# A change to a kernel

A Trainium2 kernel in Tile. Each change is traced through the code before it is run; then its result is given, and at the end why.

## The inputs

From the reference program:

~~~python
kernel_name = 'mk_adj_preln_d2_adj_1024_c7a37e'
def setup_inputs(seed: int = 0):
    np.random.seed(seed)
    _w = jnp.asarray
    def _rec_inputs():
        import jax
        import jax.numpy as jnp
        _gk = jax.random.key(seed)
        x = 7.22e-05 + 1 * jax.random.normal(jax.random.fold_in(_gk, 1), (2708, 1024), jnp.float32)
        _w = (1.0 + jnp.arange(2708, dtype=jnp.float32)) ** -0.5
        _w = _w / _w.mean()
        _pij = jnp.clip(0.0118168 * _w[:, None] * _w[None, :], 0.0, 1.0)
        _a = jax.random.uniform(jax.random.fold_in(_gk, 2), (2708, 2708)) < _pij
        adj = _a.astype(jnp.int32)
        return x, adj
    x, adj = _rec_inputs()
    def _L0_gnn_setup():
        import jax, jax.numpy as jnp
        import numpy as np
        N, D, O = (8192, 1024, 1024)
        key = jax.random.key(seed)
        ks = jax.random.split(key, 6)
        s = 1.0 / np.sqrt(D)
        x = jax.random.normal(ks[0], (N, D), dtype=jnp.float32)
        adj = jax.random.randint(ks[1], (N, N), 0, 2, dtype=jnp.int32)
        Wf = jax.random.normal(ks[2], (D, D), dtype=jnp.float32) * s
        Wg = jax.random.normal(ks[3], (D, D), dtype=jnp.float32) * s
        W = jax.random.normal(ks[4], (D, O), dtype=jnp.float32) * s
        bf = jnp.zeros((D,), dtype=jnp.float32)
        bg = jnp.zeros((D,), dtype=jnp.float32)
        bW = jnp.zeros((O,), dtype=jnp.float32)
        return {'x': x, 'adj': adj, 'Wf': Wf, 'bf': bf, 'Wg': Wg, 'bg': bg, 'W': W, 'bW': bW}
    _L0_gnn_all = _L0_gnn_setup()
    _L0_gnn_in = {k: v for k, v in _L0_gnn_all.items() if k in ('Wf', 'bf', 'Wg', 'bg', 'W', 'bW', )}
    del _L0_gnn_all
    def _L1_gnn_setup():
        import jax, jax.numpy as jnp
        import numpy as np
        N = 8192
        F_IN = 1024
        F_OUT = 1024
        ALPHA = 0.2
        NEG_INF = -9000000000000000.0
        key = jax.random.key(seed)
        k0, k1, k2, k3, k4 = jax.random.split(key, 5)
        input = jax.random.normal(k0, (N, F_IN), dtype=jnp.float32)
        W = jax.random.normal(k1, (F_IN, F_OUT), dtype=jnp.float32) * np.sqrt(2.0 / (F_IN + F_OUT)).astype(np.float32)
        a1 = jax.random.normal(k2, (F_OUT, 1), dtype=jnp.float32) * 0.05
        a2 = jax.random.normal(k3, (F_OUT, 1), dtype=jnp.float32) * 0.05
        adj = jax.random.randint(k4, (N, N), 0, 2, dtype=jnp.int32)
        return {'input': input, 'adj': adj, 'W': W, 'a1': a1, 'a2': a2}
    _L1_gnn_all = _L1_gnn_setup()
    _L1_gnn_in = {k: v for k, v in _L1_gnn_all.items() if k in ('W', 'a1', 'a2', )}
    del _L1_gnn_all
    return {
        "x": x,
        "adj": adj,
        "L0_gnn_Wf": _L0_gnn_in["Wf"],
        "L0_gnn_bf": _L0_gnn_in["bf"],
        "L0_gnn_Wg": _L0_gnn_in["Wg"],
        "L0_gnn_bg": _L0_gnn_in["bg"],
        "L0_gnn_W": _L0_gnn_in["W"],
        "L0_gnn_bW": _L0_gnn_in["bW"],
        "L1_gnn_W": _L1_gnn_in["W"],
        "L1_gnn_a1": _L1_gnn_in["a1"],
        "L1_gnn_a2": _L1_gnn_in["a2"],
    }
~~~

## The kernel

This version passes the check below. Parts that the changes do not touch are left out, as marked.

~~~python
from contextlib import ExitStack
import concourse.bass as bass
import concourse.tile as tile
from concourse import mybir
from concourse.masks import make_identity
from concourse._compat import with_exitstack
FP = mybir.dt.float32
BF = mybir.dt.bfloat16
I32 = mybir.dt.int32
AF = mybir.ActivationFunctionType
OP = mybir.AluOpType
AX = mybir.AxisListType
# ... lines 13 to 15 left out
P = 128
W = 512
B32 = 32
M1, M5, M6, M7, M3, M2, M4 = range(7)
BY_SCORES = (M1, M6, M5, M2, M7, M3, M4)
# ... lines 21 to 31 left out
        self.tc, self.nc, self.hold = tc, tc.nc, ()
# ... lines 33 to 51 left out
):
    nc = InOrder(tc)
    N, D = x.shape
    NC = D // P
    NH = NC // 2
    NP = N // W
    NM = P // 2
    NY = N - NP * W - P
    assert NP == 5 and 0 < NY <= B32 and NY % 2 == 0
    width = [W + NM, W + NM, W + NY, W, W]
    base = [sum(width[:p]) for p in range(NP)]
    F = W // P
    MONO, TINY = F * NP, F * NP + 1
    NT = TINY + 1
# ... lines 66 to 69 left out
    places.append([(slice(0, NM), base[0] + W), (slice(NM, P), base[1] + W)])
    places.append([(slice(B32 * g, B32 * g + NY), base[2] + W) for g in range(P // B32)])
    pieces = [[(t, P) for t in full(p)] + ([(MONO, NM), (MONO, NM), (TINY, NY)][p:p + 1] if p < 3 else [])
              for p in range(NP)]
    first_col = [sum(len(q) for q in pieces[:p]) for p in range(NP)]
    NCOL = sum(len(q) for q in pieces)
    HALF = first_col[1] + F
    col_of = {t: first_col[p] + i for p in reversed(range(NP)) for i, (t, _) in enumerate(pieces[p])}
    pairs = [(t, t + 1) for t in range(0, MONO, 2)]
    NQ = len(pairs)
    pair_of = {t: (t // 2, t % 2) for t in range(MONO)}
    LEFT = NQ
    units = pairs + [(MONO, TINY)]
# ... lines 83 to 91 stand in the diff
    dram = ctx.enter_context(tc.tile_pool(name="dram", bufs=1, space=bass.MemoryType.DRAM))
    def slot(name, shape=(P, WX), dt=FP):
        return slots.tile(list(shape), dt, tag="slot", name=name)
    def stream(name, shape=(P, D), dt=FP):
        return strm.tile(list(shape), dt, tag="strm", name=name)
    def in_16(o, i):
        n = o.shape[0]
        k = n // 16 * 16
        return [(o, i)] if n in (k, 1) or not k or i.shape[0] != n else [(o[:k], i[:k]), (o[k:], i[k:])]
    def load(o, i):
        for a, b in in_16(o, i):
            tc.keep_in_program_order(nc.sync.dma_start(a, b))
    def store(o, i):
        for a, b in in_16(o, i):
            nc.gpsimd.dma_start(a, b)
    def bank(name, shape=(P, W), dt=FP):
        return psum.tile(list(shape), dt, tag="bank", name=name)
    def both(name):
        return [gts.tile([P, NH * WX], FP, tag=f"gt{e}", name=f"{name}{e}") for e in range(2)]
    hs_d = [dram.tile([P, 8, NH, P], FP, name=f"hs_d{q}") for q in range(NQ)]
    NK = NQ // 2
    WH = W // 2
    hr_d = [dram.tile([P, 7, 2, 2, NK, WH], FP, name=f"hr{l}_d") for l in range(2)]
    hs2_d = [dram.tile([P, 7, 4, NK, WH], FP, name=f"hs2{l}_d") for l in range(2)]
    def rows_at(l, m, q):
        return hr_d[l][:, m, :, q % 2, q // 2]
    def as_blocks(t):
        return t.rearrange("p m (h c) -> p m h c", h=2) if len(t.shape) == 3 else t.rearrange("p (h c) -> p h c", h=2)
    hsl_d = dram.tile([P, 2, NH, P], FP, name="hsl_d")
    hgl_d = [dram.tile([P, 2, W + P], FP, name=f"hgl{l}_d") for l in range(2)]
    md_d = dram.tile([P, 7, NH, W], FP, name="md_d")
    wt_d = [dram.tile([P, 4, NH, W], FP, name=f"wt{l}_d") for l in range(2)]
    mk_d = [dram.tile([P, NQ + 1, 2, width[p]], BF, name=f"mk_d{p}") for p in range(NP)]
    r_d = [dram.tile([1, WX], FP, name=f"r_d{p}") for p in range(NP)]
    x1_d = [dram.tile([P if t < TINY else NY, D], FP, name=f"x1_d{t}") for t in range(NT)]
    ident = consts.tile([P, P], FP, name="ident")
    make_identity(nc, ident)
    eps = consts.tile([P, 1], FP, name="eps")
    nc.vector.memset(eps, EPS)
    ones = consts.tile([P, P], FP, name="ones")
    nc.vector.memset(ones, 1.0)
    tinyT = consts.tile([P, 2, NH, B32], FP, name="tinyT")
    carry = consts.tile([P, 2, NH, P], FP, name="carry")
    flip = [0]
    def copy(o, i):
        flip[0] ^= 1
        (nc.vector.tensor_copy if flip[0] else nc.scalar.copy)(o, i)
    later, credit = [], [0.0]
    ahead = [5]
    def put(us, go, fetch=None, takes_psum=False, ready=None):
        later.append([us, fetch, go, takes_psum, ready])
    def one():
        for it in later[:ahead[0]]:
            if it[1]:
                it[1]()
                it[1] = None
        us, _, go = later.pop(0)[:3]
        go()
        return us
    def behind(us, psum_free=False):
        credit[0] = min(credit[0] + us, 2 * us)
        while later and credit[0] > 0 and (psum_free or not later[0][3]) and (not later[0][4] or later[0][4]()):
            credit[0] -= one()
    def flush():
        while later:
            one()
    wab = [consts.tile([P, D], FP, name=f"wab{k}") for k in range(2)]
    def row_to_all(v, t):
        load(t, bass.AP(tensor=v.tensor, offset=v.offset, ap=[[0, P], [1, D]]))
        return t
    junk = consts.tile([P, W], BF, name="junk")
    def dot(o, a, b, more=0.0):
# ... lines 164 to 172 left out
    def spread(o, cols):
        at = 0
# ... lines 175 to 183 left out
    def columns_to_row(row, p, col):
        k = len(pieces[p])
        nc.gpsimd.dma_start(row[0:1, :W].rearrange("o (i p) -> p (o i)", p=P), col[:, :F])
        if k > F:
            n = pieces[p][F][1]
            nc.gpsimd.dma_start(row[0:1, W:W + n].rearrange("o n -> n o"), col[:n, F:k])
    def row_on_all(o, row, p, by=load):
        by(o[:, :width[p]], row[0:1, :width[p]].to_broadcast([P, width[p]]))
    def add(o, a, b):
        nc.vector.tensor_tensor(o, a, b, OP.add)
    def sub(o, a, b):
        nc.vector.tensor_tensor(o, a, b, OP.subtract)
# ... lines 196 to 216 left out
    def normalize(t, into=None):
        n = t[0].shape[0]
        if id(t) not in of_rows:
            moments(t)
        mv, rs = of_rows.pop(id(t))
        nc.vector.reciprocal(rs[:n, :1], rs[:n, :1])
        nc.vector.tensor_scalar(rs[:n, 1:], mv[:n, :1], rs[:n, :1], -1.0, op0=OP.mult, op1=OP.mult)
        for e in range(2):
            nc.scalar.activation((into or t)[e], t[e], AF.Relu, bias=rs[:n, 1:], scale=rs[:n, :1])
    def left_h(l, hm, ht):
        for e in range(2):
            store(hgl_d[l][:, e, :W], hm[e])
            for d in range(NH):
                g = slice(B32 * d, B32 * (d + 1))
                store(hgl_d[l][g, e, W:], ht[e][g, d * P:(d + 1) * P])
    def pair_h(l, q, ha, hb):
        n = P
        on = nc.vector
        if q >= NQ - F // 2:
            s1, s2, s3, s4 = (slot(f"g{i}")[:, :W] for i in range(4))
            for m, h in ((M1, ha[0]), (M2, hb[0]), (M4, hb[1])):
                store(rows_at(l, m, q), as_blocks(h))
            on.tensor_tensor(s1, ha[1], hb[1], OP.add)
            on.tensor_tensor(s2, s1, ha[0], OP.subtract)
            for m, h in ((M5, s1), (M6, s2)):
                store(rows_at(l, m, q), as_blocks(h))
            def rest():
                on.tensor_tensor(s4, hb[0], s2, OP.subtract)
                on.tensor_tensor(s3, ha[0], ha[1], OP.subtract)
                for m, h in ((M3, s4), (M7, s3)):
                    store(rows_at(l, m, q), as_blocks(h))
# ... lines 248 to 262 left out
    def sums_h():
# ... lines 264 to 271 left out
        def second(q, two):
            (a0, a1), (b0, b1) = ((t[:, 0], t[:, 1]) for t in two)
            sub(a0, b1, a0)
            sub(b0, b0, a0)
            store(rows_at(0, slice(M6, M7 + 1), q), as_blocks(two[0]))
            store(rows_at(0, M3, q), as_blocks(b0))
            store(rows_at(0, M5, q), as_blocks(b1))
            summed[0] += 1
        for q in range(NQ):
            two = []
            put(1.4, lambda q=q, two=two: first(q, two), lambda q=q, two=two: fetch(q, two))
            put(1.4, lambda q=q, two=two: second(q, two))
    BY_QUARTERS = (M2, M6, M7, M3, M4)
    made_quarters = {}
    def put_quarters(l, m, k):
        two = []
        def fetch():
            two.append(stream("hq", (P, 4, WH)))
            load(two[0], hr_d[l][:, m, :, :, k].rearrange("p h f c -> p (h f) c"))
        def go():
            a11, a12, a21, a22 = (two[0][:, i] for i in range(4))
            o = stream("hq2", (P, 4, WH))
            s1, s2, s3, s4 = (o[:, i] for i in range(4))
            add(s1, a21, a22)
            sub(s2, s1, a11)
            sub(s3, a11, a21)
            sub(s4, a12, s2)
            store(hs2_d[l][:, m, :, k], o)
            made_quarters[l, m] = made_quarters.get((l, m), 0) + 1
        put(1.7, go, fetch)
    def quarters_until(l, m):
        while made_quarters.get((l, m), 0) < NK:
            one()
# ... lines 305 to 307 left out
    r_ = consts.tile([P, NCOL], FP, name="r")
# ... lines 309 to 311 left out
        xs, hT = {}, {}
# ... lines 313 to 432 left out
        ps = bank("M_ps")
# ... lines 434 to 451 left out
    first_h = both("hT")
# ... lines 453 to 460 left out
    nc.hold = ("vector", "scalar")
# ... lines 462 to 486 left out
    while not turned_tiles.issuperset(t for t, _ in pieces[0]):
        one()
    picks = []
    for name, gs in (("pick_lo", (0, 1)), ("pick_hi", (0, 2, 3))):
        t = consts.tile([P, P], FP, name=name)
        cols = lambda g: ident[:, B32 * g:B32 * (g + 1)]
# ... lines 493 to 499 left out
    def accumulate(left, right, K, h, order, then, evict, name, prepare={}, rate=0.0, by_k=False, more={}, room=()):
        acc = {}
        at = {M1: "x", M2: "x", M5: "y", M3: "y", M6: "z", M7: "z", M4: "v" if by_k else "z"}
        for m in order:
            start = at[m] not in acc
            if start:
                acc[at[m]] = [bank(f"{name}{at[m]}{d}") for d in range(NH)]
            ps = [t[:, :h] for t in acc[at[m]]]
            whole = K - TAIL
            for k, d in ([(k, d) for k in range(whole) for d in range(NH)] + [(k, d) for d in range(NH) for k in range(whole, K)]
                         if by_k else [(k, d) for d in range(NH) for k in range(K)]):
                nc.tensor.matmul(ps[d], left(m, k, d), right(m, k), start=(start and k == 0), stop=(k == K - 1),
                                 skip_group_check=True)
                if by_k and d == NH - 1 and k < whole and (k % 3 == 2 or k == whole - 1):
                    behind(rate)
                if by_k and d == NH - 1 and k == K // 2 and (m, k) in more:
                    more[m, k]()
                if by_k and d == NH - 1 and k == whole - 1 and m in more:
                    more[m](ps)
                if k == K - 1:
                    evict[m](d, ps[d])
                    if not by_k:
                        behind(rate, m in room)
            if by_k:
                behind(rate)
            if m in prepare:
                prepare[m]()
            if m in then:
                then[m]()
    def in_pairs(name):
        return [slot(f"{name}_{g}", (P, 2, HX)) for g in range(2)]
# ... lines 531 to 561 stand in the diff
        L = {}
        def left(m, k, d):
            if m not in L:
                L.clear()
                if p == 0:
                    L[m] = [m_left.pop((m, k)) for k in range(NH)]
                else:
                    two = [stream(f"md{m}", (P, 2, W)) for _ in range(2)]
                    for g in range(2):
                        load(two[g], md_d[:, m, 2 * g:2 * g + 2, :])
# ... lines 572 to 579 stand in the diff
            for g in range(2):
                i = lambda t: t[g][:, :, :h]
                if m == M3:
                    sub(i(B[M5]), i(u2), i(B[M1]))
                elif m == M7:
                    sub(i(B[M6]), i(B[M3]), i(B[M5]))
                    sub(i(B[M7]), i(B[M3]), i(u2))
                else:
                    sub(i(B[M4]), i(B[M2]), i(B[M6]))
        ub = lambda d: u[:, d:d + 1]
        evict = {M1: lambda d, ps: nc.scalar.copy(part(m1, d), ps),
                 M5: lambda d, ps: add(part(m15, d), ps, part(m1, d)),
                 M2: lambda d, ps: nc.scalar.activation(part(B[M1], d), ps, AF.Identity, bias=ub(d)),
# ... lines 593 to 596 left out
        accumulate(left, right, NH, h, (M1, M2, M5, M6, M3, M7, M4), then, evict, "q",
                   {M1: second, M2: fourth, M3: lambda: sides(M3), M7: lambda: sides(M7), M4: lambda: sides(M4)},
                   rate=1.2 if p == 0 else 1.5, room=(M1, M2, M7, M4) if p == 0 else ())
# ... lines 600 to 648 left out
    def first_masks(p, step):
        fetch, convert, turn = makers[p]
        if step == 0:
            fetch(0)
            fetch(1)
        elif step == 1:
            convert(0)
        else:
            turn(0, 0)
            turn(0, 1)
# ... lines 659 to 667 left out
        for i, (_, n) in enumerate(pieces[p]):
# ... lines 669 to 675 left out
        for i, (_, n) in enumerate(pieces[p]):
            nc.vector.tensor_reduce(m[:n, i:i + 1], turned[i], AX.X, OP.max)
        return m
    def inverse_sums(p, acc):
        w = width[p]
        r = slot("rr")
        for o in range(0, w, w // 2):
            ps = bank("sum_ps")[:, :w // 2]
            nc.tensor.matmul(ps, ones, acc[:, o:o + w // 2], start=True, stop=True)
            nc.vector.reciprocal(r[:, o:o + w // 2], ps)
        return r
    exps, LAG = [0], 2
    def sums_until(n):
        while summed[0] < n:
            one()
    def exps_until(n):
        while exps[0] < n:
            one()
# ... lines 694 to 699 left out
    def aggregate(l, p, S, sm, then={}, rate=3.0):
# ... lines 701 to 703 left out
        lo, hi = slice(0, h), slice(h, w)
        T1 = [slot("T1", (P, 2, HX)) for _ in range((NQ + 1) // 2)]
        t1 = lambda q: T1[q // 2][:, q % 2, :h]
        wa_ = lambda q: S[pairs[q][0]]
        wb_ = lambda q: S[pairs[q][1]]
# ... lines 709 to 711 left out
        def second():
            exps_until(2 * NQ + 2 + LAG)
            for q in range(NQ):
                sub(wa_(q)[:, hi], wb_(q)[:, hi], wa_(q)[:, hi])
            for q in range(NQ):
                sub(wa_(q)[:, lo], wb_(q)[:, hi], t1(q))
        def fourth():
            for q in range(NQ):
                sub(wb_(q)[:, lo], wb_(q)[:, lo], wa_(q)[:, lo])
        hc = {}
        def left(m, q, d):
            k, f_ = q // 2, q % 2
            if (m, k) not in hc:
                hc[m, k] = stream("hc", (P, 4, WH))
                load(hc[m, k], hr_d[l][:, m, :, :, k].rearrange("p h f c -> p (h f) c"))
            return hc[m, k][:, d // 2 * 2 + f_, d % 2 * P:(d % 2 + 1) * P]
        def left_over(ps, e, s, start=False):
            two = stream("hl", (P, W + P))
            load(two, hgl_d[l][:, e])
            for d in range(NH):
                nc.tensor.matmul(ps[d], two[:, d * P:(d + 1) * P], S[MONO][:, s], start=start, stop=False,
                                 skip_group_check=True)
            for d in range(NH):
                g = slice(B32 * d, B32 * d + NY)
                nc.tensor.matmul(ps[d], two[g, W:], S[TINY][g, s], start=False, stop=start, skip_group_check=True)
        def into_m15():
            ps = [bank(f"gw{d}")[:, :h] for d in range(NH)]
            left_over(ps, 1, hi, True)
            for d in range(NH):
                add(get("m15", d), ps[d], get("m15", d))
        def right(m, q):
            if m == M5:
                return t1(q)
            s = wa_(q) if m in (M1, M6, M7) else wb_(q)
            return s[:, hi if m in (M3, M7) else lo]
        G = [None, None]
        tmp = {}
        part = lambda t, d: t[d // 2][:, d % 2, :h]
        def g(e, d, s):
            if G[0] is None:
                G[:] = both("gT")
            return G[e].rearrange("p (c i) -> p c i", c=NH)[:, d, s]
        def get(name, d):
            if name not in tmp:
                tmp[name] = in_pairs(name)
            return part(tmp[name], d)
# ... lines 758 to 764 left out
        order, prepare = (M1, M5, M2, M6, M3, M7, M4), {M5: second, M2: fourth}
        if first:
            order, prepare = (M1, M2, M4, M5, M6, M3, M7), {M1: second, M2: fourth}
            evict[M4] = lambda d, ps: add(get("m14", d), ps, get("m1", d))
            evict[M7] = lambda d, ps: (add(g(1, d, hi), ps, get("m15", d)), add(g(1, d, lo), ps, get("m14", d)))
        inverse = []
        of = lambda e, s: G[e].rearrange("p (c i) -> p c i", c=NH)[:, :, s]
        by = lambda s, k: inverse[0][:, s].rearrange("p (o i) -> p o i", o=1).to_broadcast([P, NH, k])
        def scale():
            for e, s, k in ((0, slice(0, w), w), (1, hi, h)):
                nc.gpsimd.tensor_tensor(of(e, s), of(e, s), by(s, k), OP.mult)
        accumulate(left, right, NQ, h, order, then, evict, "g",
                   {**prepare, M3: lambda: inverse.append(inverse_sums(p, sm)), M7: scale}, rate=rate,
                   by_k=True, more={M2: lambda ps: left_over(ps, 0, lo), M3: lambda ps: left_over(ps, 0, hi),
# ... lines 779 to 784 stand in the diff
        t1 = slot("wT1")[:, :W]
        sub(t1, b12, b11)
        sub(b12, b22, b12)
        sub(b22, b22, t1)
        sub(b21, b21, b22)
        for i, s in enumerate((t1, b22, b12, b21)):
            store(wt_d[l][:, i, k, :], s)
    def load_W(l, m):
        ts = [stream("w", (P, 2, W)) for _ in range(2)]
        for g, t in enumerate(ts):
            if m in (M1, M2, M3):
                r, c = (2 * g * P, 0) if m == M1 else ((2 * g + NH) * P, 0 if m == M2 else W)
# ... lines 797 to 800 left out
    def project(l, p, G, finish, then={}, by_pair=False, rate=2.0):
# ... lines 802 to 823 left out
        def for_other(m, w_):
# ... lines 825 to 828 left out
            for k in range(NH):
                if other == MONO:
                    nc.tensor.matmul(ps, carry[:, e, k], w_[k], start=(start and k == 0), stop=(k == NH - 1),
                                     skip_group_check=True)
# ... lines 833 to 845 left out
        for j, group in enumerate([[t] for t in todo] if by_pair else [todo]):
            acc, tmp = {}, {}
            left = lefts.pop(j)
            for m in order:
# ... lines 850 to 853 left out
                for i, (ta, tb, _, _) in enumerate(group):
# ... lines 855 to 857 left out
                    for k in range(NH):
                        nc.tensor.matmul(ps, left[i][m][:, k, :], w_[k], start=(start and k == 0), stop=(k == NH - 1),
                                         skip_group_check=True)
# ... lines 861 to 881 left out
                    behind(rate)
                if other and m in (M1, M2, M5, M3):
                    for_other(m, w_)
                if m in then:
                    then.pop(m)()
                if by_pair and m == M6 and j + 1 < len(todo):
                    lefts[j + 1] = [left_of(*todo[j + 1])]
    wa = consts.tile([P, 2, NC], FP, name="wa")
    f = [consts.tile([P, n], FP, name=f"f{k}") for k, n in enumerate((NCOL, NT))]
    f2s = consts.tile([P, NT], FP, name="f2s")
    for k in range(2):
# ... lines 893 to 898 stand in the diff
                    row_to_all(a, wab[k2])
                ab.extend(halves(t) for t in wab)
            rows[l, k] = [load_rows(w_in[l], c, "w_rows") for c in (k, k + NH)]
        def go(l, k):
            two = rows.pop((l, k))
            if l == 1:
                for i, c in enumerate((k, k + NH)):
# ... lines 906 to 914 stand in the diff
    known = set()
    mx = [None] * NP
    def once(q, k):
        return NY if units[q][k] == TINY else P
    def raise_max(p, q, k, mk):
        w, n = width[p], once(q, k)
        if mx[p] is None:
            mx[p] = slot(f"mx{p}")
            nc.gpsimd.memset(mx[p], -2 * BIG)
        t = units[q][k]
        nc.vector.scalar_tensor_tensor(mx[p][:n, :w], mk[:n], f[1][:n, t:t + 1], mx[p][:n, :w], op0=OP.add, op1=OP.max)
# ... lines 926 to 930 left out
    def scores(p, B):
        w = width[p]
        h = w // 2
        lo, hi = slice(0, h), slice(h, w)
# ... lines 935 to 941 left out
        S = [None] * NT
        rates = (0.6, 1.0, 0.65, 0.65, 0.65)
        lefts = {}
        def product(q, m, ps, start):
            n, i = P, BY_SCORES.index(m)
            if i % 2 == 0:
                t = stream("As", (P, 2, NH, P))
                lefts[q] = t
                k = min(2, 7 - i)
                load(t[:, :k].rearrange("p m c j -> p (m c j)"),
                     hs_d[q][:, i:i + k].rearrange("p m c j -> p (m c j)"))
            for c in range(NH):
                nc.tensor.matmul(ps[:n, :h], lefts[q][:, i % 2, c, :n], B[m][c // 2][:, c % 2, :h],
                                 start=(start and c == 0), stop=(c == NH - 1), skip_group_check=True)
# ... lines 956 to 971 left out
        nc.hold = ("vector",)
        left_over = None
# ... lines 974 to 1011 left out
        sm, st = slot("Sa"), slot("Sb")
        S[MONO], S[TINY] = sm, st
        X, Y, Z = (bank(f"s{k}") for k in "xyz")
# ... lines 1015 to 1036 left out
        for s, pick in zip((lo, hi), picks):
            V = bank("sv")
# ... lines 1039 to 1043 left out
        nc.hold = ()
        return S, acc
    def softmax(p, S, m):
        w = width[p]
        mb, sm = slot("mb"), slot("sm")
# ... lines 1049 to 1063 left out
        return sm
    def shifts1(p, between=None):
        k, t0 = len(pieces[p]), first_col[p]
        top = column_max(p, mx[p], between)[:, :k]
        f1 = f[0][:, t0:t0 + k]
        z, m, c, d = (stats.tile([P, 5], FP, name=nm)[:, :k] for nm in ("z", "m1", "none", "m2"))
        nc.vector.tensor_add(z, f1, top)
        nc.vector.tensor_scalar(c, top, -BIG / 2, None, op0=OP.is_ge)
        nc.vector.tensor_scalar(d, top, -BIG / 2, -BIG, op0=OP.is_lt, op1=OP.mult)
        nc.vector.scalar_tensor_tensor(m, z, ALPHA, z, op0=OP.mult, op1=OP.max)
        nc.vector.tensor_mul(m, m, c)
        nc.vector.tensor_add(m, m, d)
# ... lines 1076 to 1082 stand in the diff
            c = t if k else col_of[t]
            dot(f[k][:, c:c + 1], done_rows[t], halves(wab[k]))
            if k == 1:
                nc.vector.tensor_scalar(f2s[:, t:t + 1], f[1][:, t:t + 1], ALPHA, None, op0=OP.mult)
            elif t == MONO:
                nc.gpsimd.dma_start(f[0][:NM, HALF:HALF + 1], f[0][NM:, c:c + 1])
        q, k = pair_of.get(t, (LEFT, t - MONO))
        mine = units[q]
        whole = all(s in done_rows for s in mine)
        if panel_of[t] == NP - 1:
            done_rows[t] = row_halves("h_last")
            normalize(xt, done_rows[t])
# ... lines 1095 to 1101 left out
            else:
                raise_later.pop()()
                dots(1)
                raise_it()
                put(1.6, lambda: dots(0))
                rest = []
                make = lambda: rest.append(pair_h(1, q, *(done_rows[s] for s in pairs[q])))
                if q == NQ - 1:
                    got["zm"] = shifts1(0, make)
                else:
                    make()
# ... lines 1113 to 1118 stand in the diff
            for p in range(NP):
                if generated[p] > q:
                    put_max(p, q)
        put(1.5, lambda: moments(xt))
        put(0.5, lambda: normalize(xt))
        put(1.6, lambda: dots(0))
        put(1.6, lambda: dots(1))
        if whole and q == LEFT:
            put(0.0, lambda: left_h(1, *(done_rows[s] for s in mine)))
            put(0.0, met)
# ... lines 1129 to 1134 stand in the diff
        return [t[:, e] for e in range(2)]
    def bias_of_W(o, n, k):
        return bass.AP(tensor=bw.tensor, offset=bw.offset + o, ap=[[0, n], [1, k]])
    def finish0(p):
        xs, seen = {}, {}
        def start(ts):
            for t in ts:
                if p == NP - 1:
                    first_mask[t] = load_mask(0, *pair_of[t])
                if t == TINY:
# ... lines 1145 to 1177 left out
    got = {}
    generated = [0] * NP
    before, spreaded = {}, []
    def scores_before():
        w = width[0]
        f1b = slot("f1b")
        def go(q, mk):
            n, t = P, pairs[q][0]
            before[t] = slot("P")
            s = before[t][:n, :w]
            nc.scalar.activation(s, f1b[:n, :w], AF.Identity, bias=f2s[:n, t:t + 1], scale=ALPHA)
            nc.vector.scalar_tensor_tensor(s, f1b[:n, :w], f[1][:n, t:t + 1], s, op0=OP.add, op1=OP.max)
            add(s, s, mk[0][:n, :w])
        spread(f1b, columns_of(0, f[0][:, first_col[0]:]))
        for q in range(NQ):
            if panel_of[pairs[q][0]] < NP - 1 and panel_of[pairs[q][1]] < NP - 1:
                mk = []
                put(1.8, lambda q=q, mk=mk: go(q, mk), lambda q=q, mk=mk: mk.append(load_mask(0, q, 0)))
    def take_max(p):
        got["m"] = column_max(p, got["acc"])
    def take_softmax(p):
        got["sm"] = softmax(p, got["S"], got["m"])
    B = project_q(0, {M1: lambda: first_masks(0, 0), M2: lambda: first_masks(0, 1), M7: lambda: first_masks(0, 2)})
    G = {}
    for p in range(NP):
        got["S"], got["acc"] = scores(p, B)
        generated[p] = NQ + 1
# ... lines 1205 to 1237 stand in the diff
        w = width[p]
        ub, vb1, sm = slot("ub"), slot("vb1"), slot("sm")
        def spreads():
            spread(ub, columns_of(p, z))
            spread(vb1, columns_of(p, m))
        if p == 0:
            mb = slot("mb")
            spread(mb, columns_of(p, shift))
        else:
            spreads()
        S = [None] * NT
# ... lines 1249 to 1280 left out
    def finish1(p):
# ... lines 1282 to 1293 left out
        def go(t, e, c):
# ... lines 1295 to 1297 left out
            if t == TINY:
                for ps, to in by_quarters(out, places[t][0][1], e):
                    store(to, xs[t][e][ps])
                return
            for ps, r in places[t]:
                store(out[r:r + ps.stop - ps.start, e * W:(e + 1) * W], xs[t][e][ps])
        return start, None, go
    def take_shifts(p):
        flush()
        got["zm"] = shifts1(p)
    def take_weights(p):
        got["P"] = weights1(p, *got["zm"])
    take_weights(0)
    for p in range(NP):
# ... lines 1312 to 1319 stand in the diff
_OUTS = [((2708, 1024), "float32")]
def kernel(**inputs):
    import numpy as _np
    import concourse.bacc as _bacc
    import concourse.tile as _tile
    from concourse import mybir as _mybir
    from concourse.bass_utils import run_bass_kernel_spmd as _run
    nc = _bacc.Bacc("TRN2", target_bir_lowering=False, num_devices=1)
    arrays, args = {}, []
    for name in _INS:
        a = _np.ascontiguousarray(inputs[name])
        arrays[f"in_{name}_dram"] = a
        args.append(nc.dram_tensor(f"in_{name}_dram", a.shape, _mybir.dt.from_np(a.dtype), kind="ExternalInput").ap())
    for i, (shape, dtype) in enumerate(_OUTS):
        dt = _mybir.dt.from_np(_np.dtype(dtype))
        args.append(nc.dram_tensor(f"out_{i}_dram", shape, dt, kind="ExternalOutput").ap())
# ... lines 1336 to 1338 left out
    got = tuple(r.results[0][f"out_{i}_dram"] for i in range(len(_OUTS)))
    return got[0]
~~~

## The check

Each version is built for the chip and then run in the instruction-level simulator with its race detector on. The run must end, and the outputs must be finite and agree with the reference within bounds. A version can fail by a data race, a semaphore race, a deadlock, NaN or inf, wrong values, a read of memory that it has not written, or a refusal by the build. The simulator fills memory that was never written with NaN and refuses most reads of bytes that still belong to an earlier tile. Tile gives a tile its slot at its first write; tiles of one tag take their slots in the order in which the code first writes them, while other ready work may be reordered; a deadlock over slots is found when the kernel is built.

## Change 1, to the kernel above

~~~diff
--- before.py
+++ after.py
@@ -83,9 +83,8 @@
     order_of_units = [(q, k) for k in range(2) for q in range(NQ)] + [(LEFT, 0), (LEFT, 1)]
     WX, HX = width[0], width[0] // 2
     consts = ctx.enter_context(tc.tile_pool(name="consts", bufs=1))
-    slots = ctx.enter_context(tc.tile_pool(name="slots", bufs=48))
+    slots = ctx.enter_context(tc.tile_pool(name="slots", bufs=53))
     strm = ctx.enter_context(tc.tile_pool(name="strm", bufs=10))
-    quarters = ctx.enter_context(tc.tile_pool(name="quarters", bufs=5))
     gts = ctx.enter_context(tc.tile_pool(name="gts", bufs=1))
     stats = ctx.enter_context(tc.tile_pool(name="stats", bufs=4))
     psum = ctx.enter_context(tc.tile_pool(name="psum", bufs=8, space=bass.MemoryType.PSUM))
@@ -531,31 +530,36 @@
     def project_q(p, then={}):
         w = width[p]
         h = w // 2
-        R = first_h if p == 0 else both("hT")
-        lo, hi = (t.rearrange("p (c i) -> p c i", c=NH) for t in R)
+        halved = lambda t: [t.rearrange("p (c i) -> p c i", c=NH)[:, 2 * g:2 * g + 2] for g in range(2)]
+        lo, hi = ((halved(t) for t in first_h) if p == 0 else
+                  ([stream("hT", (P, 2, WX)) for _ in range(2)] for _ in range(2)))
         o = 0
         for t, n in pieces[p]:
             if p == 0:
                 break
             for e, side in enumerate((lo, hi)):
-                s = side[:, :, o:o + n]
-                if t == TINY:
-                    nc.scalar.copy(s, tinyT[:, e, :, :NY])
-                elif t == MONO:
-                    load(s, hsl_d[:, e, :, NM:])
-                else:
-                    q, k = pair_of[t]
-                    load(s, hs_d[q][:, (BY_SCORES.index(M4 if k else M2) if e else 7 if k else BY_SCORES.index(M1))])
+                for g in range(2):
+                    s, cs = side[g][:, :, o:o + n], slice(2 * g, 2 * g + 2)
+                    if t == TINY:
+                        nc.scalar.copy(s, tinyT[:, e, cs, :NY])
+                    elif t == MONO:
+                        load(s, hsl_d[:, e, cs, NM:])
+                    else:
+                        q, k = pair_of[t]
+                        load(s, hs_d[q][:, (BY_SCORES.index(M4 if k else M2) if e else 7 if k else BY_SCORES.index(M1)), cs])
             o += n
         T1 = in_pairs("qT1")
+        lo_, hi_ = slice(0, h), slice(h, w)
         for g in range(2):
-            sub(T1[g][:, :, :h], lo[:, 2 * g:2 * g + 2, h:w], lo[:, 2 * g:2 * g + 2, :h])
-        sub(lo[:, :, h:w], hi[:, :, h:w], lo[:, :, h:w])
+            sub(T1[g][:, :, :h], lo[g][:, :, h:w], lo[g][:, :, :h])
+        for g in range(2):
+            sub(lo[g][:, :, h:w], hi[g][:, :, h:w], lo[g][:, :, h:w])
         def second():
             for g in range(2):
-                sub(lo[:, 2 * g:2 * g + 2, :h], hi[:, 2 * g:2 * g + 2, h:w], T1[g][:, :, :h])
+                sub(lo[g][:, :, :h], hi[g][:, :, h:w], T1[g][:, :, :h])
         def fourth():
-            sub(hi[:, :, :h], hi[:, :, :h], lo[:, :, :h])
+            for g in range(2):
+                sub(hi[g][:, :, :h], hi[g][:, :, :h], lo[g][:, :, :h])
         B = [in_pairs(f"B{m}") for m in range(7)]
         m1, m15, u2 = in_pairs("m1"), in_pairs("m15"), in_pairs("u2")
         part = lambda t, d: t[d // 2][:, d % 2, :h]
@@ -572,8 +576,8 @@
                     L[m] = [two[k // 2][:, k % 2] for k in range(NH)]
             return L[m][k][:, d * P:(d + 1) * P]
         def right(m, k):
-            return {M1: lo[:, k, :h], M2: hi[:, k, :h], M3: hi[:, k, h:w], M5: T1[k // 2][:, k % 2, :h],
-                    M6: lo[:, k, :h], M7: lo[:, k, h:w], M4: hi[:, k, :h]}[m]
+            t, s = {M1: (lo, lo_), M2: (hi, lo_), M3: (hi, hi_), M5: (T1, lo_), M6: (lo, lo_), M7: (lo, hi_), M4: (hi, lo_)}[m]
+            return t[k // 2][:, k % 2, s]
         def plus(o, a, bias, b):
             nc.vector.scalar_tensor_tensor(o, a, bias, b, op0=OP.add, op1=OP.add)
         def sides(m):
@@ -779,6 +783,163 @@
                                     M4: lambda ps: left_over(ps, 1, lo), (M7, NQ // 2): into_m15})
         nc.vector.tensor_tensor(of(1, lo), of(1, lo), by(lo, h), OP.mult)
         return [t.rearrange("p (c i) -> p c i", c=NH) for t in G]
+    def aggregate_quartered(l, p, S, sm, then={}, rate=3.0, fine=1.2):
+        w = width[p]
+        h = w // 2
+        hb = h // 2
+        lo, hi = slice(0, h), slice(h, w)
+        T1 = [slot("T1", (P, 2, HX)) for _ in range(NK)]
+        t1 = lambda q: T1[q // 2][:, q % 2, :h]
+        wa_ = lambda q: S[pairs[q][0]]
+        wb_ = lambda q: S[pairs[q][1]]
+        G = both("gT")
+        quad = lambda e, s: G[e].rearrange("p (c i) -> p c i", c=NH)[:, :, s]
+        exps_until(NQ)
+        for q in range(NQ):
+            sub(t1(q), wa_(q)[:, hi], wa_(q)[:, lo])
+        def operand(m, q):
+            if m in (M5, M4):
+                return t1(q)
+            s = wa_(q) if m in (M1, M6, M7) else wb_(q)
+            return s[:, hi if m in (M3, M7) else lo]
+        hc = {}
+        def left(m, q, d):
+            k, f_ = q // 2, q % 2
+            if (m, k) not in hc:
+                hc[m, k] = stream("hc", (P, 4, WH))
+                load(hc[m, k], hr_d[l][:, m, :, :, k].rearrange("p h f c -> p (h f) c"))
+            return hc[m, k][:, d // 2 * 2 + f_, d % 2 * P:(d % 2 + 1) * P]
+        def part_of(m, k, i):
+            f_, b = i
+            return operand(m, 2 * k + f_)[:, b * hb:(b + 1) * hb]
+        sums = {}
+        def quarter_sums(m):
+            for k in range(NK):
+                r11, r12, r21, r22 = (part_of(m, k, i) for i in ((0, 0), (0, 1), (1, 0), (1, 1)))
+                four = slot("quarter", (P, 4, WX // 4))
+                t = {n: four[:, i, :hb] for i, n in enumerate((M5, M6, M7, M4))}
+                sub(t[M5], r12, r11)
+                sub(t[M6], r22, t[M5])
+                sub(t[M7], r22, r12)
+                sub(t[M4], r21, t[M6])
+                sums[m, k] = t
+        def inner_right(m, n, k):
+            return sums[m, k][n] if n in sums[m, k] else part_of(m, k, {M1: (0, 0), M2: (1, 0), M3: (1, 1)}[n])
+        def product(m, n, ps, start):
+            quarters_until(l, m)
+            t = stream("hc2", (P, NK, WH))
+            if n in (M1, M2, M4):
+                load(t, hr_d[l][:, m, int(n == M4), int(n != M1)])
+            else:
+                load(t, hs2_d[l][:, m, {M5: 0, M6: 1, M7: 2, M3: 3}[n]])
+            for k in range(NK):
+                for d in range(2):
+                    nc.tensor.matmul(ps[:, d], t[:, k, d * P:(d + 1) * P], inner_right(m, n, k),
+                                     start=(start and k == 0 and d == 0), stop=(k == NK - 1), skip_group_check=True)
+            behind(fine)
+        def bank2(name):
+            return bank(name)[:, :2 * hb].rearrange("p (d i) -> p d i", d=2)
+        def left_over(banks, e, s, fresh):
+            two = stream("hl", (P, W + P))
+            load(two, hgl_d[l][:, e])
+            cols = lambda b: slice(s.start + b * hb, s.start + (b + 1) * hb)
+            def tiny(r):
+                for (a, b), ps in banks.items():
+                    d = r ^ b
+                    g = slice(B32 * (2 * a + d), B32 * (2 * a + d) + NY)
+                    nc.tensor.matmul(ps[:, d], two[g, W:], S[TINY][g, cols(b)], start=((a, b) in fresh and r == 0), stop=False,
+                                     skip_group_check=True)
+            tiny(0)
+            for (a, b), ps in banks.items():
+                for d in range(2):
+                    c = 2 * a + d
+                    nc.tensor.matmul(ps[:, d], two[:, c * P:(c + 1) * P], S[MONO][:, cols(b)],
+                                     start=False, stop=False, skip_group_check=True)
+            tiny(1)
+        def first_sums():
+            exps_until(2 * NQ + 2 + LAG)
+            quarter_sums(M2)
+        def second():
+            for q in range(NQ):
+                sub(wa_(q)[:, lo], wb_(q)[:, hi], t1(q))
+            for q in range(NQ):
+                sub(wa_(q)[:, hi], wb_(q)[:, hi], wa_(q)[:, hi])
+        def fourth():
+            for q in range(NQ):
+                sub(t1(q), wb_(q)[:, lo], wa_(q)[:, lo])
+        def first_product(d, ps):
+            nc.scalar.copy(quad(0, lo)[:, d], ps)
+            nc.scalar.copy(quad(1, lo)[:, d], ps)
+        accumulate(left, operand, NQ, h, (M1, M5), then,
+                   {M1: first_product, M5: lambda d, ps: add(quad(0, hi)[:, d], ps, quad(0, lo)[:, d])}, "g",
+                   {M5: second}, rate=rate, by_k=True, more={(M5, NQ // 2): first_sums})
+        inverse = []
+        by = lambda s, c, k: inverse[0][:, s].rearrange("p (o i) -> p o i", o=1).to_broadcast([P, c, k])
+        def scale():
+            for t, s, k in ((quad(0, slice(0, w)), slice(0, w), w), (quad(1, hi), hi, h)):
+                nc.gpsimd.tensor_tensor(t, t, by(s, NH, k), OP.mult)
+        place = {M2: [(0, lo)], M6: [(0, hi), (1, lo)], M7: [(1, hi), (1, lo)], M3: [(0, hi)], M4: [(1, lo)]}
+        more_of = {M2: (0, lo), M3: (0, hi), M4: (1, lo)}
+        def into_place(m, V, r):
+            for e, s in place[m]:
+                o = quad(e, s)[:, 2 * r:2 * r + 2]
+                add(o, V[r][:, :, :h], o)
+        def corner():
+            four = {(a, b): bank2("gu") for a in range(2) for b in range(2)}
+            left_over(four, 1, hi, four)
+            for (a, b), ps in four.items():
+                at = lambda e: quad(e, slice(h + b * hb, h + (b + 1) * hb))[:, 2 * a:2 * a + 2]
+                add(at(1), ps, at(0))
+        before_next = {M2: lambda: (fourth(), quarter_sums(M6)), M6: lambda: quarter_sums(M7),
+                       M7: lambda: quarter_sums(M3), M3: lambda: quarter_sums(M4)}
+        left_out = None
+        for m in BY_QUARTERS:
+            V = in_pairs("V")
+            c11, c12 = (V[0][:, :, b * hb:(b + 1) * hb] for b in range(2))
+            c21, c22 = (V[1][:, :, b * hb:(b + 1) * hb] for b in range(2))
+            X = bank2("gx")
+            product(m, M1, X, True)
+            nc.scalar.copy(c21, X)
+            if left_out:
+                left_out()
+            Z = bank2("gz")
+            product(m, M6, Z, True)
+            add(c12, Z, c21)
+            Y = bank2("gy")
+            product(m, M5, Y, True)
+            add(c22, Y, c21)
+            if m == M7:
+                corner()
+            if m in before_next:
+                before_next[m]()
+            product(m, M2, X, False)
+            if m not in more_of:
+                nc.scalar.copy(c11, X)
+            product(m, M7, Z, False)
+            add(c22, Z, c22)
+            product(m, M3, Y, False)
+            if m in more_of:
+                U = bank2("gu")
+                left_over({(0, 0): X, (0, 1): Y, (1, 0): Z, (1, 1): U}, *more_of[m], [(1, 1)])
+                nc.scalar.copy(c11, X)
+            add(c12, Y, c12)
+            if m in more_of:
+                add(c22, U, c22)
+            into_place(m, V, 0)
+            def left_out(m=m, V=V, Z=Z, c21=c21):
+                product(m, M4, Z, False)
+                add(c21, Z, c21)
+                into_place(m, V, 1)
+                if m == M3:
+                    scale()
+            if m == M6:
+                inverse.append(inverse_sums(p, sm))
+            if m in then:
+                then[m]()
+        left_out()
+        o = quad(1, lo)
+        nc.vector.tensor_tensor(o, o, by(lo, NH, h), OP.mult)
+        return [t.rearrange("p (c i) -> p c i", c=NH) for t in G]
     w_in = [w0, w1]
     def right_of_W(l, k, los, his):
         b11, b12, b21, b22 = los[:, :W], los[:, W:], his[:, :W], his[:, W:]
@@ -893,6 +1054,7 @@
         nc.vector.memset(f[k], 0.0)
     def prepare_W():
         ab, rows = [], {}
+        todo_W[0] = 2 * NH
         def fetch(l, k):
             if l == 1 and not ab:
                 for k2, a in enumerate((a1, a2)):
@@ -906,9 +1068,14 @@
                     for j in range(2):
                         dot(wa[:, j, c:c + 1], halves(two[i]), ab[j])
             right_of_W(l, k, *two)
+            todo_W[0] -= 1
         for l in range(2):
             for k in range(NH):
                 put(2.7 if l == 0 else 8.0, lambda l=l, k=k: go(l, k), lambda l=l, k=k: fetch(l, k))
+    todo_W = [0]
+    def flush_W():
+        while todo_W[0]:
+            one()
     def spread_wa():
         for k in range(2):
             spread(wab[k], [wa[:, k, c:c + 1] for c in range(NC)])
@@ -1076,7 +1243,7 @@
         sub(z, f1, m)
         nc.vector.scalar_tensor_tensor(c, f1, ALPHA, m, op0=OP.mult, op1=OP.subtract)
         return z, c, m
-    done_rows, first_mask, raise_later = {}, {}, []
+    done_rows, first_mask, raise_later, quads_met = {}, {}, [], {}
     def rows_done(t, xt):
         done_rows[t] = xt
         def dots(k):
@@ -1113,6 +1280,9 @@
                 rest[0]()
                 for p in range(1, NP):
                     put_max(p, q)
+                if q == NQ - 1:
+                    for m in BY_QUARTERS:
+                        put_quarters(1, m, q // 2)
             return
         def met():
             known.add(q)
@@ -1129,6 +1299,10 @@
         elif whole:
             put(2.7, lambda: pair_h(1, q, *(done_rows[s] for s in pairs[q])))
             put(0.0, met)
+            quads_met[q // 2] = quads_met.get(q // 2, 0) + 1
+            if quads_met[q // 2] == 2:
+                for m in BY_QUARTERS:
+                    put_quarters(1, m, q // 2)
     def halves_of_tiny(name):
         t = slot(name)[:, :2 * P].rearrange("p (e j) -> p e j", e=2)
         nc.gpsimd.memset(t, 0.0)
@@ -1205,33 +1379,31 @@
         ahead[0] = 2
         S = got["S"]
         hooks = {M1: lambda p=p: take_max(p), M2: lambda p=p: take_softmax(p)}
+        masks = {m: lambda i=i, p=p: first_masks(p + 1, i) for i, m in enumerate((M6, M3, M7) if p == 0 else (M1, M5, M7))}
         if p == 0:
+            for t in range(1, NP):
+                columns_to_row(r_d[t], t, r_[:, first_col[t]:])
             hooks[M1] = lambda: (take_max(0), sums_until(3))
             sums_h()
+            B = project_q(1, hooks)
+            ahead[0] = 1
+            G[0] = aggregate(0, 0, S, got["sm"], {M4: lambda: sums_until(NQ), M5: prepare_W, **masks})
+            ahead[0] = 2
+            for m in BY_QUARTERS:
+                for k in range(NK):
+                    put_quarters(0, m, k)
+            continue
+        if p == 1:
+            flush_W()
+            spread_wa()
+        nc.hold = ("vector",)
+        project(0, p - 1, G.pop(p - 1), finish0(p - 1), hooks)
+        nc.hold = ()
+        if p == NP - 1:
+            scores_before()
+        G[p] = aggregate_quartered(0, p, S, got["sm"])
         if p + 1 < NP:
-            B = project_q(p + 1, hooks)
-        else:
-            nc.hold = ("vector",)
-            project(0, p - 1, G.pop(p - 1), finish0(p - 1), hooks)
-            nc.hold = ()
-            scores_before()
-        then = {M4: lambda: sums_until(NQ), M5: prepare_W} if p == 0 else {}
-        ahead[0] = 1 if p == 0 else 2
-        if p == NP - 2:
-            then[M2] = lambda: first_masks(NP - 1, 0)
-            then[M6] = lambda: first_masks(NP - 1, 1)
-            then[M7] = lambda: first_masks(NP - 1, 2)
-        G[p] = aggregate(0, p, S, got["sm"], then)
-        if p == 0:
-            flush()
-            ahead[0] = 2
-            for s in range(1, NP):
-                columns_to_row(r_d[s], s, r_[:, first_col[s]:])
-            spread_wa()
-        if p < NP - 2:
-            project(0, p, G.pop(p), finish0(p), {M1: lambda p=p: first_masks(p + 1, 0),
-                                                 M5: lambda p=p: first_masks(p + 1, 1),
-                                                 M7: lambda p=p: first_masks(p + 1, 2)})
+            B = project_q(p + 1, masks)
     flush()
     project(0, NP - 1, G.pop(NP - 1), finish0(NP - 1), by_pair=True, rate=0.0)
     def weights1(p, z, m, shift):
@@ -1312,8 +1484,8 @@
         S, sm = got["P"]
         then = {}
         if p + 1 < NP:
-            then = {M3: lambda p=p: take_shifts(p + 1), M7: lambda p=p: take_weights(p + 1)}
-        g = aggregate(1, p, S, sm, then, rate=4.0)
+            then = dict(zip((M7, M3) if p else (M3, M7), (lambda p=p: take_shifts(p + 1), lambda p=p: take_weights(p + 1))))
+        g = (aggregate_quartered if p else aggregate)(1, p, S, sm, then, rate=4.0)
         project(1, p, g, finish1(p), by_pair=(p == NP - 1), rate=1.7)
 _INS = ["x", "adj", "L0_gnn_Wf", "L0_gnn_bf", "L0_gnn_Wg", "L0_gnn_bg", "L0_gnn_W", "L0_gnn_bW",
         "L1_gnn_W", "L1_gnn_a1", "L1_gnn_a2"]
~~~

### Trace

1. The diff, hunk by hunk.
- Pools: `slots` goes from 48 to 53 bufs and `quarters` (5 bufs) is removed.
- `project_q`: for p > 0, `lo` and `hi` become four `strm` tiles `[P, 2, WX]` in place of `both("hT")` (tags `gt0`, `gt1`).
- `right`: indexes the halved tiles.
- New `aggregate_quartered`: tags `slot`, `strm`, `gt0/1`, `bank`; reads `hr_d`, `hs2_d`, `hgl_d`.
- `todo_W` and `flush_W`: a counter on the `later` queue.
- `rows_done`: queues `put_quarters(1, ...)`.
- Layer 0 loop: new order, and `columns_to_row` moves earlier.
- Layer 1 loop: quartered form for p > 0, hooks at M7 and M3.

2. Constants. width = [576, 576, 532, 512, 512], NQ = 10, NK = 5, NH = 4, WH = 256; h = 288, 266, 256; hb = 144, 133, 128.

3. SBUF. A slot was at most 576 × 4 = 2304 B; five more add 11520 B. A `quarter` slot is 4 × 144 × 4 = 2304 B and fits. Does the `strm` tag grow? Tiles of one tag are sized to the largest. The largest printed `strm` tiles of the passing code are 4096 B: `(P, D)`, `(P, 2, W)`, `(P, 4, WH)`, `(P, 2, NH, P)`. The new `hT` tile is 2 × 576 × 4 = 4608 B, and `hc2` is NK × WH × 4 = 5 × 256 × 4 = 5120 B. Ten bufs at 5120 B take 51200 B against 40960 B, a growth of 10240 B, unless a left-out tile was already larger.

4. Total per partition, in bytes, from printed lines:
- `slots` 53 × 2304 = 122112
- `strm` 51200
- `gts` 2 × 4 × 576 × 4 = 18432
- `ident` 512, `ones` 512, `tinyT` 1024, `carry` 4096, `wab` 8192, `junk` 1024, `picks` 1024: 16384
- small constants (`eps`, `r_`, `wa`, `f`, `f2s`): about 500

The sum is about 208600. The Trainium skill, SBUF — State Buffer, gives about 208 KiB usable on trn2, 212992 B. The margin is about 4350 B for `stats` (4 bufs of small tiles) and left-out constants. The printed kernel calls `quarters.tile` nowhere; the left-out lines cannot be checked. If the removed pool held five 2304 B tiles the move of 11520 B is neutral, and the net growth is the 10240 B. The printed total fits, narrowly.

5. `project_q`, p > 0. The loads fill columns 0..w of all four tiles piece by piece, `cs` selecting chunks 0:2 and 2:4 of `hs_d`, `hsl_d`, `tinyT`. Reads stop at w. The four tiles stay live to M4, beside two `md` tiles per product, which leaves four of ten `strm` slots for queued fetches with `ahead` = 2. At p + 1 = 1 the queue holds `sums_h` items; each pair's tiles are released by `second`, which the queue runs directly after `first`. No cycle shows. `right` maps chunk k to `t[k // 2][:, k % 2]`, matching the old slices.

6. Outer algebra. With a = `wa_`, b = `wb_`: T1 = a.hi − a.lo; `second` writes a.lo = b.hi − T1 (M6) and a.hi = b.hi − a.hi (M7). `fourth` writes t1 = b.lo − a.lo (M4), after M5 has consumed t1. `quarter_sums(M2)` reads b.lo, never overwritten. `quarter_sums(M6)` runs after `second`. Accumulators: `accumulate` puts M1 in "x" and M5 in "y". Results:
- (0,lo) = M1 + M2
- (0,hi) = M1 + M5 + M6 + M3
- (1,lo) = M1 + M6 + M7 + M4
- (1,hi): `corner` runs in M7's trip and adds the left-over to (0,hi). M6's row 0 was placed in its own trip and row 1 by `left_out()` early in M7's trip, before `corner`; M3 comes later. So (1,hi) = M1 + M5 + M6 + left-over, then + M7.

These are the Winograd sums, given signs of M4's operands equal to those of `aggregate`.

7. Inner algebra. X = P1, c21 = P1, c12 = P6 + P1, c22 = P5 + P1. Then X = P1 + P2 → c11; Z = P6 + P7, c22 = P1 + P5 + P6 + P7; Y = P5 + P3, c12 = P1 + P6 + P5 + P3; Z gains P4, c21 = P1 + P6 + P7 + P4. With left-overs, Z receives block (1,0) after c22 has read it, and U feeds c22. P4's left is quarter (h=1, f=1) = a22 and its right r21 − t6 is −T4, so addition is right. P2's left is (h=0, f=1), which is `a12` in `put_quarters`. The `hs2_d` index map M5:0, M6:1, M7:2, M3:3 agrees with s1..s4.

8. PSUM bits. `bank2` holds two regions d = 0, 1 in one bank, 288 columns at most. The Trainium skill, PSUM — Partial Sum Buffer, states that a start clears the bits of the whole bank over the written quadrants and that a later group on disjoint columns overwrites where bits are clear. `start` is set only at k = 0, d = 0; d = 1 then overwrites. In `left_over`, fresh bank (a,b) starts with d = b, writing all 128 output partitions; the MONO matmul accumulates on d = b and overwrites the other region; `tiny(1)` accumulates. Correct sums follow.

9. Row tiles. That page warns that different row tiles must not write one bank together. `tiny(0)` uses rows 32·(2a + b): four row tiles into four different banks. Eight full-array matmuls lie between it and `tiny(1)`, which again spreads over four banks. The bank (1,1) ends the MONO run, and `tiny(1)` begins at (0,0). No adjacent pair of row tiles shares a bank.

10. Bank count. At `corner`: X, Z, Y, four `gu` = 7; the previous Z was released by `left_out`. `inverse_sums` in M6's trip adds two beside Z. `fine` calls `behind` without `psum_free`. Hook `take_shifts` at M7 runs with only Z open; `take_weights` likewise at M3. Eight suffice.

11. Scaling. `scale` runs in M3's `left_out`, after (0,·) and (1,hi) are final; (1,lo) is scaled last. `inverse` exists from M6. GpSimd touches SBUF only.

12. `gts` tags (one buf). G[0] lives until `project(0, 0)` in trip p = 1; `project_q(2)` no longer takes `gt`; `both("gT")` follows `project`. The order closes.

13. Producers. `put_quarters(0, ...)` is queued after `sums_until(NQ)` at M4. `quarters_until` pops until five exist. Layer 1: quads 0..3 (q 0..7, panels 0..3) are queued after both `pair_h`; quad 4 at q = 9 after `rest[0]()`. Whether q = 8's rest was run by then lies in left-out lines. `flush_W` precedes `spread_wa`, and `todo_W` is bound before `prepare_W` is called at M5. `r_` is filled in left-out lines ahead of `columns_to_row`, which still precedes `first_masks(1, 0)`.

14. Slot pressure. In `aggregate_quartered`: S 22, T1 5, two generations of quarters 10, V 4, `sm`, `rr`. In layer 1 `take_weights` at M3 adds 22 new S tiles; old pair tiles: `wa_` last read in M7, `wb_` in M3's products, traced before the hook. Roughly 22 + T1 5 + quarters 5 + V 2 + MONO/TINY 2 + `mx` 4 + weights' 4 + 2 stays under 53. In layer 0, B is now built after the aggregate, so its 14 slots are not held.

15. Weighing. No printed line yields a certain fault. The residual risks rank: SBUF margin of about 4 KB (build refusal), then a slot deadlock in left-out code, then added rounding from the second Winograd level in fp32. The riskiest new access is the shared-bank accumulation, closed by `start=(start and k == 0 and d == 0)`. The version is expected to pass.

Verdict before the run: it passes the check (chance of passing: 62 in 100).

### Result

The version failed with a data race.

~~~text
PsumBankConflict: PSUM bank conflict (core 0): PE WRITE(gx_5483) and the earlier PE WRITE(gx_5483) both use PSUM bank 7, partitions 0-31, and nothing orders them: the earlier instruction is PE instruction #1844 and engine PE is only synchronized with PE instructions through #1833. PSUM collision: two Tensor Engine matmuls from different row tiles (stationary operands at SBUF partitions 0 and 32, tiling mode 32x128) write the same PSUM bank quadrant (partitions 0-127 and 0-127) without ordering. The PE array runs different row tiles of one tiling mode concurrently; on trn2 this is NRT error 1004 (PSUM_COLLISION) at 4 or more fp32 columns per matmul and silently wrong sums at 1-2 columns.
Prior Instruction I-5623 :  PE Matmult wait:S[DMAHW7_49]>=1344 out=[dt.float32@gx_5483_set:[[512, 128], [1, 144]]] in=[dt.float32@Sb_4876_set:[[576, 20], [1, 144]], dt.float32@hl_5621_set+512:[[640, 20], [1, 128]]] start_tensor_calc=False stop_tensor_calc=False tile_size=(32, 128) tile_position=(0, 0) 
Current Instruction I-5635 :  PE Matmult out=[dt.float32@gx_5483_set+144:[[512, 128], [1, 144]]] in=[dt.float32@Sb_4876_set+18432:[[576, 20], [1, 144]], dt.float32@hl_5621_set+20992:[[640, 20], [1, 128]]] start_tensor_calc=False stop_tensor_calc=False tile_size=(32, 128) tile_position=(32, 0)  update:S[PE_49]+=13
~~~

## Trying a fix

The message names two matmuls into one tile, gx_5483. The prior one, I-5623 (#1844), has tile_position (0, 0) and writes d = 0. The current one, I-5635, has (32, 0) and writes at +144, d = 1. PE is synchronized only through #1833. In the new `left_over`, X is bank (0, 0): `tiny(0)` takes group 0, `tiny(1)` group 1, because `g` follows `2 * a + d` while `bank2` puts both d in one bank. Step 9 counted the matmuls between as a separation; queue order does not order different row tiles of one tiling mode in this check. All four banks get two groups, in `corner` too; `aggregate` gives each bank one. A repair needs one row tile per bank. Loading every chunk's tiny rows at partition 0 supplies it and keeps the shared banks.

~~~diff
--- before.py
+++ after.py
@@ -841,13 +841,15 @@
             return bank(name)[:, :2 * hb].rearrange("p (d i) -> p d i", d=2)
         def left_over(banks, e, s, fresh):
-            two = stream("hl", (P, W + P))
-            load(two, hgl_d[l][:, e])
+            two = stream("hl", (P, 2 * W))
+            load(two[:, :W], hgl_d[l][:, e, :W])
+            for c in range(NH):
+                load(two[:B32, W + c * P:W + (c + 1) * P], hgl_d[l][B32 * c:B32 * (c + 1), e, W:])
             cols = lambda b: slice(s.start + b * hb, s.start + (b + 1) * hb)
             def tiny(r):
                 for (a, b), ps in banks.items():
                     d = r ^ b
-                    g = slice(B32 * (2 * a + d), B32 * (2 * a + d) + NY)
-                    nc.tensor.matmul(ps[:, d], two[g, W:], S[TINY][g, cols(b)], start=((a, b) in fresh and r == 0), stop=False,
-                                     skip_group_check=True)
+                    c = 2 * a + d
+                    nc.tensor.matmul(ps[:, d], two[:NY, W + c * P:W + (c + 1) * P], S[TINY][:NY, cols(b)],
+                                     start=((a, b) in fresh and r == 0), stop=False, skip_group_check=True)
             tiny(0)
             for (a, b), ps in banks.items():
~~~

Every tiny matmul now has both operands at partition 0, so each bank sees a single row tile, and queue order is enough. `S[TINY]` must hold the same weights in every group, as `aggregate` already requires by using group d for each chunk d. The `hl` tile grows to 4096 B, below `hc2` at 5120 B, so SBUF does not grow. Four small loads are added per call. The main risk is a later fault, in slots or values, that the first one hid. Chance of passing: 77 in 100.

The patched version passed the check.

The run confirms the cause. The conflict is gone and no second fault shows; it was not run on a chip. The patch cures the fault: no bank receives tiny matmuls from two row tiles, and no wait between the matmuls of a bank is added. One row tile per bank is not the only repair, as the try has it: a wait between the two row tiles would also meet the rule. It moves the tiny matmuls of all four banks to one row tile, so it gives up any overlap between row tiles on different banks. No other printed line needs the same repair.

## Why change 1 failed

The rule comes from the Trainium skill, PSUM — Partial Sum Buffer: different row tiles must not access one bank at the same time, and software must synchronise them. Before the change each `ps[d]` had its own bank and one row tile.

A true overlap gives error 1004 on a chip at 4 or more fp32 columns per matmul, as here, where matmuls start and end in program order; whether this pair, with eight full-array matmuls issued in between, overlaps there has not been run.

The trace in hindsight. Step 9 reached the right lines and the right rule, then closed on a sentence that is true but does not settle the question: "No adjacent pair of row tiles shares a bank." The test that it needed was per bank, not per adjacent pair. It gave start partitions only for `tiny(0)`. Tabulating both calls would have shown partitions 0 then 32 for (0,0), 32 then 0 for (0,1), 64 then 96 for (1,0) and 96 then 64 for (1,1).

Step 15 then named the shared-bank accumulation as the riskiest new access, but closed only its written-bits. Its sentence "No printed line yields a certain fault." was false: the printed lines of `left_over` give the fault that the check reports. The sums of steps 3 and 4 recount correctly; the patched version changes no pool size, and its build accepted the space.

Step 14 has two slips that did not decide the run. In trip 0 `B = project_q(1, hooks)` still stands before `aggregate(0, 0, ...)`, so the 14 slots of `B` are held there. At the M3 hook of layer 1 two generations of quarters are live, M3's for `left_out` and M4's from `before_next`, so its sum is 51 rather than 46, still under 53.

To carry over. When several matmuls of fewer than 128 rows write one PSUM bank, whether into one output or several, list the stationary start partition of every such matmul per bank and 32-partition quadrant written. Different row tiles of one tiling mode on the same bank and quadrant need a wait or an explicit drain between them, or can be brought to one row tile or to different banks or quadrants; other matmuls issued in between did not count as ordering in this check.
